# A change to a kernel

A Trainium2 kernel in raw Bass. Each change is traced through the code before it is run; then its result is given, and at the end why.

## The inputs

The reference program's inputs, by name, type and shape:

~~~text
x: float32 [64, 64, 256]
ctx_2048: float32 [64, 64, 256]
L0_xattn_Wn: float32 [64, 64]
L0_xattn_bn: float32 [64]
L0_xattn_Wm: float32 [64, 64]
L0_xattn_bm: float32 [64]
L0_xattn_Wl: float32 [64, 64]
L0_xattn_bl: float32 [64]
L0_xattn_Wo: float32 [64, 64]
L0_xattn_bo: float32 [64]
L1_xattn_ln1_scale: float32 [256]
L1_xattn_ln1_offset: float32 [256]
L1_xattn_wq1: float32 [256, 2048]
L1_xattn_bq1: float32 [2048]
L1_xattn_wk1: float32 [256, 2048]
L1_xattn_bk1: float32 [2048]
L1_xattn_wv1: float32 [256, 2048]
L1_xattn_bv1: float32 [2048]
L1_xattn_wo1: float32 [2048, 256]
L1_xattn_bo1: float32 [256]
L1_xattn_bias_k1: float32 [1, 1, 16, 128]
L1_xattn_bias_v1: float32 [1, 1, 16, 128]
L1_xattn_ln2_scale: float32 [256]
L1_xattn_ln2_offset: float32 [256]
L1_xattn_wq2: float32 [256, 2048]
L1_xattn_bq2: float32 [2048]
L1_xattn_wk2: float32 [256, 2048]
L1_xattn_bk2: float32 [2048]
L1_xattn_wv2: float32 [256, 2048]
L1_xattn_bv2: float32 [2048]
L1_xattn_wo2: float32 [2048, 256]
L1_xattn_bo2: float32 [256]
L1_xattn_bias_k2: float32 [1, 1, 16, 128]
L1_xattn_bias_v2: float32 [1, 1, 16, 128]
L1_xattn_ln_mlp_scale: float32 [256]
L1_xattn_ln_mlp_offset: float32 [256]
L1_xattn_w_fc1: float32 [256, 1024]
L1_xattn_b_fc1: float32 [1024]
L1_xattn_w_fc2: float32 [1024, 256]
L1_xattn_b_fc2: float32 [256]
~~~

## The kernel

This version passes the check below. Parts that the changes do not touch are left out, as marked.

~~~python
import concourse.bass as bass
from concourse import mybir
F32 = mybir.dt.float32
F32R = mybir.dt.float32r
ACT = mybir.ActivationFunctionType
ALU = mybir.AluOpType
AX = mybir.AxisListType
P = 128
BATCH, Q, D = 64, 64, 256
H, K, F = 16, 128, 1024
LAYERS = 2
TOK = 512
BLOCKS = BATCH * Q // TOK
PAIRS = TOK // P
DC = D // P
HG = 4
GROUPS = H // HG
SLOTS = GROUPS * PAIRS
# ... lines 19 to 25 left out
def projections(slot, last):
# ... lines 27 to 36 left out
    if last and slot >= 11:
# ... lines 38 to 43 left out
EARLY = {SLOTS: ("Q", 0, 1), SLOTS + 1: ("Q", 1, 1)}
# ... lines 45 to 58 left out
def block_plan(last):
    uses = [u for s in range(SLOTS) for part in projections(s, last) for u in part]
    return bank_plan(uses + (list(EARLY.values()) if last else []), len(PROLOGUE) % 2, PROLOGUE[-2:])
def first_block_plan():
    return bank_plan(FIRST_X + [("Q", 0, 0), ("Q", 1, 0)] + PROLOGUE, 0, [])
def split_now(slot, first, last):
    if first:
        return SLOT_SPLITS.get(slot, [])
    return [("q", slot - Q_SPLIT_SLOT)] if last and slot >= Q_SPLIT_SLOT else []
# ... lines 68 to 71 left out
def ge_apart(engine, sem, value, apart):
    engine.wait_ge(sem, value)
    engine.sem_inc(apart, 1)
class Space:
    def __init__(self, nc, at):
        self.nc, self.at = nc, at
    def put(self, name, shape, dtype=F32, at=None):
        size = 4
        for n in shape[1:]:
            size *= n
        if at is None:
            at = self.at
            self.at += (size + 31) // 32 * 32
        t = self.nc.alloc_sbuf_tensor_at(name, shape, dtype, offset=at)
        t_at = at
        return t, t_at
def build(nc, x, ctx, zw, zb, weights, rows, ln, bo, b2, out):
    base = (nc.sbuf_base + 31) // 32 * 32
    sp = Space(nc, base)
    w_hi, w_lo, w_raw, w_at = {}, {}, {}, {}
    PIECE = DC * HG * K
    for n in "qkvo":
        w_hi[n], w_at[n] = sp.put("w_hi_" + n, [P, GROUPS, PIECE], F32R)
        w_lo[n], lo_at = sp.put("w_lo_" + n, [P, GROUPS, PIECE], F32R)
        w_raw[n], _ = sp.put("w_raw_" + n, [P, GROUPS, PIECE], F32, lo_at)
    q_sb, shared_at = sp.put("q_sb", [P, 2, HG, TOK])
    k_sb, _ = sp.put("k_sb", [P, 2, HG, 2 * PAIRS, KEYS])
    v_sb, v_at = sp.put("v_sb", [P, PAIRS, HG * K])
    rows_sb, _ = sp.put("rows_sb", [P, K], F32, v_at + 2 * HG * K * 4)
    h_hi, _ = sp.put("h_hi", [P, DC, TOK], F32R)
    h_lo, _ = sp.put("h_lo", [P, DC, TOK], F32R)
    c_hi, _ = sp.put("c_hi", [P, DC, TOK], F32R)
    c_lo, shared_end = sp.put("c_lo", [P, DC, TOK], F32R)
    shared_end += DC * TOK * 4
    x_st, _ = sp.put("x_st", [P, PAIRS, D])
    kv_st, _ = sp.put("kv_st", [P, PAIRS, D])
    ln_bc, _ = sp.put("ln_bc", [P, 2, D])
    s_sb, _ = sp.put("s_sb", [P, HG, KEYS])
# ... lines 110 to 121 stand in the diff
    st6, _ = sp.put("st6", [P, PAIRS, 6])
    mv, _ = sp.put("mv", [P, PAIRS, 2])
    rstd, _ = sp.put("rstd", [P, PAIRS])
    mhalf, _ = sp.put("mhalf", [P, PAIRS])
    assert sp.at <= nc.sbuf_usable_end, (sp.at, nc.sbuf_usable_end)
    bq_c, bk_c, bkey_c = prm[:, 0:H], prm[:, H:2 * H], prm[:, 2 * H:3 * H]
    zs = Space(nc, shared_at)
    z_x, _ = zs.put("z_x", [P, ZX, D])
    z_s, _ = zs.put("z_s", [P, ZS, D])
    z_o, _ = zs.put("z_o", [P, 2, D], F32, w_at["o"] + 3 * PIECE * 4)
    z_v, _ = zs.put("z_v", [P, 2, 2, P])
    z_xn, _ = zs.put("z_xn", [P, D])
    z_sn, _ = zs.put("z_sn", [P, D])
    z_mn, _ = zs.put("z_mn", [P, 2, D])
    z_mm, _ = zs.put("z_mm", [P, D])
    z_p, _ = zs.put("z_p", [P, 2, 2, 2, D])
    z_pt, _ = zs.put("z_pt", [P, 2, 2, D])
    z_w, _ = zs.put("z_w", [P, 4, P])
    z_wt, _ = zs.put("z_wt", [P, 4, P])
    z_b, _ = zs.put("z_b", [P, 4])
    z_c, _ = zs.put("z_c", [P, 1])
    z_st6, _ = zs.put("z_st6", [P, 2, 6])
    z_mv, _ = zs.put("z_mv", [P, 2, 2, 2])
    z_rs, _ = zs.put("z_rs", [P, 2, 2])
    z_nmx, _ = zs.put("z_nmx", [P, 2, 2])
    z_sum, _ = zs.put("z_sum", [P, 2, 2])
    z_rc, _ = zs.put("z_rc", [P, 2, 2])
    assert zs.at <= v_at + 2 * HG * K * 4
    g_hi, _ = sp.put("g_hi", [P, FT, TOK], F32R, w_at["k"])
    g_lo, _ = sp.put("g_lo", [P, FT, TOK], F32R, w_at["k"] + 16384)
    g_raw, _ = sp.put("g_raw", [P, 4, TOK], F32, w_at["v"])
    b2_bc, _ = sp.put("b2_bc", [P, D], F32, w_at["v"] + 8192)
    ps_pr = [nc.alloc_psum_tensor(f"ps_pr{i}", [P, 512], F32) for i in range(2)]
    ps_l = nc.alloc_psum_tensor("ps_l", [P, 2, 512], F32)
    ps_t = nc.alloc_psum_tensor("ps_t", [P, 512], F32)
    ps_c = nc.alloc_psum_tensor("ps_c", [P, 512], F32)
    ps_o = [nc.alloc_psum_tensor(f"ps_o{i}", [P, 512], F32) for i in range(2)]
    scr = nc.dram_tensor("x_scratch", (3 * BLOCKS, TOK, D), F32, kind="Internal").ap()
    names = """apart_dve apart_pool ident_ok consts_ok
    z_wld z_wt_mm z_wt_ev z_wl_mm z_wl_ev z_bias z_zero z_ld0 z_ld1 z_ld2 z_ld3 z_so0 z_so1
    z_st z_mvd z_eps z_rsd z_norm_x z_norm_s z_s1 z_vmm z_m_ev z_v_ev z_l z_nmx_ok z_exp z_rec z_normd z_t z_pt_ev0 z_pt_ev1 z_pv z_outd
# ... lines 163 to 169 stand in the diff
    z_ld = [S.z_ld0, S.z_ld1, S.z_ld2, S.z_ld3]
    z_so = [S.z_so0, S.z_so1]
    z_pt_ev = [S.z_pt_ev0, S.z_pt_ev1]
    w_ld = {"q": S.wq_ld, "k": S.wk_ld, "v": S.wv_ld, "o": S.wo_ld}
    w_hi_ok = {"q": S.wq_hi, "k": S.wk_hi, "v": S.wv_hi, "o": S.wo_hi}
    w_ok = {"q": S.wq_ok, "k": S.wk_ok, "v": S.wv_ok, "o": S.wo_ok}
    tok = lambda a: a.rearrange("(j p) d -> p j d", p=P)
    xp = x.rearrange("(i p) d -> i p d", p=P)
    cp = ctx.rearrange("(i p) d -> i p d", p=P)
    cb = ctx.rearrange("(b t) d -> b t d", t=TOK)
    ob = out.rearrange("(b t) d -> b t d", t=TOK)
    sp_pairs = scr.rearrange("b (j p) d -> (b j) p d", p=P)
    def evac_of(use, gb):
        kind, idx, nxt = use
        sem = {"Q": S.q_ev, "K": S.k_ev, "V": S.v_ev, "X": S.x_ev}[kind]
        return sem, (gb + nxt) * (4 if kind == "X" else SLOTS) + idx + 1
    with nc.Block() as block:
        @block.sync
        def _(e):
            def load_piece(n, group, stage):
                src = weights[4 * stage + "qkvo".index(n)].rearrange("p (g c) -> p g c", g=GROUPS)
                e.dma_start(w_raw[n][:, group, :], src[:, group, :]).then_inc(w_ld[n], 16)
            def load_w(n, stage):
                for group in range(GROUPS):
                    load_piece(n, group, stage)
            def load_rows(stage):
                e.dma_start(rows_sb[0:5 * H, :], rows[stage]).then_inc(S.rows_ld, 16)
# ... lines 197 to 203 stand in the diff
            def z_store(i, r):
                e.wait_ge(S.z_outd, i + 1)
                e.dma_start(sp_pairs[i], z_o[:, r % 2, :]).then_inc(z_so[r % 2], 16)
            z_load(0, 0)
            for half in range(2):
                r = slice(64 * half, 64 * half + 64)
                e.dma_start(z_w[r, :, r], zw.rearrange("n p c -> p n c")).then_inc(S.z_wld, 16)
                e.dma_start(z_b[r, :], zb).then_inc(S.z_wld, 16)
            for k in range(1, ZS):
# ... lines 213 to 219 stand in the diff
                z_load(i, i)
            for i in range(ZX):
                z_store(i, i)
                z_load(i + ZAHEAD, i + ZAHEAD)
                for n in range(2):
                    load_piece("qkvo"[i // 2], 2 * (i % 2) + n, 0)
            with e.Fori(1, ZPAIRS // ZX - 1) as g:
                for r in range(ZX):
                    z_store(g * ZX + r, r)
                    z_load(g * ZX + (r + ZAHEAD), r + ZAHEAD)
            for k in range(2):
                e.wait_ge(z_so[k], 16 * PAIRS // 2)
            e.dma_start(x_st[:], tok(scr[0])).then_inc(S.x_ld, 16)
            e.dma_start(kv_st[:], tok(cb[0])).then_inc(S.kv_ld, 16)
            for i in range(ZPAIRS - ZX, ZPAIRS):
                z_store(i, i)
                if i + ZAHEAD < ZPAIRS:
                    z_load(i + ZAHEAD, i + ZAHEAD)
            for k in range(2):
                e.wait_ge(z_so[k], 16 * ZPAIRS // 2)
            def store_out(gb):
                e.wait_ge(S.xout_done, gb + 1)
# ... lines 242 to 253 left out
            for layer in range(LAYERS):
                g0 = layer * BLOCKS
                gl = g0 + BLOCKS - 1
                sp_block(g0, layer == 0, 1)
                with e.Fori(1, BLOCKS - 1) as b:
                    sp_block(b + g0, False, b + 1)
                e.wait_ge(S.xh_done, gl + 1)
                load_ln(layer + 1)
                sp_block(gl, False, 0)
                e.wait_ge(S.q_mm, (gl + 1) * SLOTS)
                load_w("q", layer + 1)
                if layer + 1 < LAYERS:
                    e.wait_ge(S.k_mm, (gl + 1) * SLOTS)
                    load_w("k", layer + 1)
                e.wait_ge(S.v_mm, (gl + 1) * SLOTS)
                if layer + 1 < LAYERS:
                    load_w("v", layer + 1)
                else:
                    e.dma_start(b2_bc[:], b2.partition_broadcast(P)).then_inc(S.m_bld, 16)
                e.wait_ge(S.pv_done, gl * SLOTS + (SLOTS - 1))
                load_rows(layer + 1)
# ... lines 275 to 281 stand in the diff
                e.dma_start(kv_st[:], tok(scr[b + m0])).then_inc(S.m_xld, 16)
            e.wait_ge(S.x_mm, m0 * 4 + 4)
            m_load(1)
            store_out(m0 - 1)
            e.wait_ge(S.x_st_ok, m0 * 16)
            e.dma_start(x_st[:], tok(scr[m0])).then_inc(S.m_rld, 16)
            def m_store(b):
                e.wait_ge(S.m_out, b * 2 + 2)
                e.dma_start(tok(ob[b]), x_st[:]).then_inc(S.m_sto, 16)
                e.wait_ge(S.m_sto, b * 16 + 16)
            def m_residual(b):
                m_store(b - 1)
                e.dma_start(x_st[:], tok(scr[b + m0])).then_inc(S.m_rld, 16)
            with e.Fori(1, BLOCKS - 1) as b:
                e.wait_ge(S.m_x, b * 2)
                m_load(b + 1)
                m_residual(b)
            m_residual(BLOCKS - 1)
            m_store(BLOCKS - 1)
        @block.gpsimd
# ... lines 302 to 313 stand in the diff
                k, par = r % ZS, r % 2
                ge_apart(e, S.z_mvd, i + 1, S.apart_pool)
                e.tensor_scalar(z_rs[:, par, :], z_mv[:, par, :, 1], EPS, None, ALU.add).then_inc(S.z_eps, 1)
                e.wait_ge(S.z_eps, i + 1)
                e.tensor_tensor(z_rs[:, par, :], z_rs[:, par, :], mhalf[:, 0:2], ALU.pow).then_inc(S.z_rsd, 1)
                ge_apart(e, S.z_rsd, i + 1, S.apart_pool)
                if not (isinstance(i, int) and i == 0):
                    ge_apart(e, S.z_s1, i, S.apart_pool)
                e.tensor_scalar(z_sn[:], z_s[:, k, :], z_mv[:, par, 1, 0:1], z_rs[:, par, 1:2], ALU.subtract, ALU.mult).then_inc(S.z_norm_s, 1)
            def rstd_of(n):
                ge_apart(e, S.mv_done, n, S.apart_pool)
                e.tensor_scalar(rstd[:], mv[:, :, 1], EPS, None, ALU.add).then_inc(S.eps_done, 1)
                e.wait_ge(S.eps_done, n)
                e.tensor_tensor(rstd[:], rstd[:], mhalf[:], ALU.pow).then_inc(S.rs_done, 1)
            def affine(n):
                e.wait_ge(S.xn_done, n)
                e.tensor_tensor(x_st[:], x_st[:], ln_bc[:, 0:1, :].to_broadcast([P, PAIRS, D]), ALU.mult).then_inc(S.aff_done, 1)
                e.wait_ge(S.aff_done, n)
                e.tensor_tensor(x_st[:], x_st[:], ln_bc[:, 1:2, :].to_broadcast([P, PAIRS, D]), ALU.add).then_inc(S.xh_done, 1)
            def bias_columns(hg):
                par = hg % 2
                e.tensor_copy(k_sb[:, par, :, :, Q], bkey_c[:, HG * hg:HG * hg + HG].unsqueeze(2)
                              .to_broadcast([P, HG, 2 * PAIRS])).then_inc(S.bias_col, 1)
            def split_low(n, group, stage):
                e.wait_ge(w_hi_ok[n], stage * GROUPS + (group + 1))
                if group:
                    e.wait_ge(w_ok[n], stage * GROUPS + group)
# ... lines 341 to 351 stand in the diff
                    bias_columns(hg)
                    splits(range(0, 5) if hg == 1 else range(5, 8))
                rstd_of(gb + 2)
                ge_apart(e, S.qk_done, gb * SLOTS + PAIRS * 2, S.apart_pool)
                bias_columns(3)
                if last:
                    e.wait_ge(S.lnb_ld, layer * 16 + 32)
                affine(gb + 2)
# ... lines 360 to 366 stand in the diff
                for r in range(2, 2 + ZS):
                    z_normalise(g * ZS + r, r)
            rstd_of(1)
            for i in range(ZPAIRS - 2, ZPAIRS):
                z_normalise(i, i)
            e.wait_ge(S.lnb_ld, 16)
            affine(1)
            for group in range(GROUPS):
                split_low("q", group, 0)
            with e.Fori(0, LAYERS) as layer:
                g0 = layer * BLOCKS
                ge_apart(e, S.prm_ok, layer + 1, S.apart_pool)
                bias_columns(0)
                pool_block(g0, True, False, layer)
                with e.Fori(1, BLOCKS - 1) as b:
                    pool_block(b + g0, False, False, layer)
                pool_block(g0 + (BLOCKS - 1), False, True, layer)
            def m_norm(n):
                ge_apart(e, S.m_mv, n, S.apart_pool)
                e.tensor_scalar(rstd[:], mv[:, :, 1], EPS, None, ALU.add).then_inc(S.m_eps, 1)
                e.wait_ge(S.m_eps, n)
                e.tensor_tensor(rstd[:], rstd[:], mhalf[:], ALU.pow).then_inc(S.m_rs, 1)
                e.wait_ge(S.m_xn, n)
                e.tensor_tensor(kv_st[:], kv_st[:], ln_bc[:, 0:1, :].to_broadcast([P, PAIRS, D]), ALU.mult).then_inc(S.m_aff, 1)
                e.wait_ge(S.m_aff, n)
                e.tensor_tensor(kv_st[:], kv_st[:], ln_bc[:, 1:2, :].to_broadcast([P, PAIRS, D]), ALU.add).then_inc(S.m_xh, 1)
            def m_residual(n):
                e.wait_ge(S.m_rld, n * 16)
                e.tensor_tensor(x_st[:], x_st[:], b2_bc[:].unsqueeze(1).to_broadcast([P, PAIRS, D]), ALU.add).then_inc(S.m_res, 1)
# ... lines 396 to 401 left out
        def _(e):
            def z_exp(i, par, b):
                e.wait_ge(S.z_nmx_ok, i * 2 + (b + 1))
                for tc in range(2):
                    ins = e.activation(z_p[:, par, b, tc, :], ps_l[:, b, 256 * tc:256 * tc + 256], ACT.Exp,
                                       bias=z_nmx[:, b, tc:tc + 1], accum_out=z_sum[:, b, tc:tc + 1])
                ins.then_inc(S.z_exp, 1)
            def z_ptev(i):
                e.wait_ge(S.z_t, i * 2 + 2)
                e.activation(z_pt[:, 1].rearrange("p a t -> p (a t)"), ps_c[:], ACT.Copy).then_inc(S.z_pt_ev1, 1)
            def z_evac_m(i):
                e.wait_ge(S.z_s1, i + 1)
                for b in range(2):
                    r = slice(64 * b, 64 * b + 64)
                    e.activation(z_mn[r, b, :], ps_pr[0][r, 0:256], ACT.Identity, bias=z_b[r, 0:1])
                e.activation(z_mm[:], ps_pr[0][:, 256:512], ACT.Identity, bias=z_b[:, 1:2]).then_inc(S.z_m_ev, 1)
            def z_evac_v(i, k, first=False):
                e.wait_ge(S.z_vmm, i + 1)
                if not first:
                    e.wait_ge(S.z_pv, i - 1)
                e.activation(z_v[:, k].rearrange("p a b -> p (a b)"), ps_pr[1][:, 0:256], ACT.Copy).then_inc(S.z_v_ev, 1)
            e.wait_ge(S.z_wt_mm, 1)
            e.activation(z_wt[:].rearrange("p a b -> p (a b)"), ps_pr[0][:], ACT.Copy).then_inc(S.z_wt_ev, 1)
# ... lines 425 to 431 stand in the diff
            first_plan = first_block_plan()
            def split_high(n, group, stage):
                if group == 0:
                    e.wait_ge(w_ld[n], (stage + 1) * 16 * GROUPS)
                e.activation(w_hi[n][:, group, :], w_raw[n][:, group, :], ACT.Copy).then_inc(w_hi_ok[n], 1)
            def evac(use, bank, gb):
                kind, idx, nxt = use
                n = gb + nxt
                if kind == "Q":
                    e.wait_ge(S.q_mm, n * SLOTS + (idx + 1))
                    e.activation(q_sb[:, idx // HG % 2, idx % HG, :], ps_pr[bank][:], ACT.Identity,
                                 bias=bq_c[:, idx:idx + 1]).then_inc(S.q_ev, 1)
                elif kind == "K":
                    e.wait_ge(S.k_mm, n * SLOTS + (idx + 1))
                    e.activation(k_sb[:, idx // HG % 2, idx % HG, :, 0:Q], ps_pr[bank][:].rearrange("p (a c) -> p a c", c=Q),
                                 ACT.Identity, bias=bk_c[:, idx:idx + 1]).then_inc(S.k_ev, 1)
                elif kind == "X":
                    dst = h_hi if idx < 2 else c_hi
                    t = 256 * (idx % 2)
                    e.wait_ge(S.x_mm, n * 4 + (idx + 1))
                    e.activation(dst[:, :, t:t + 256], ps_pr[bank][:].rearrange("p (c t) -> p c t", c=DC), ACT.Copy).then_inc(S.x_hi_ev, 1)
# ... lines 453 to 473 left out
                evac(u, first_plan[u][0], 0)
            def act_slot(gb, s, first, last, layer, plan, uses, work=True):
                B = gb * SLOTS
                def exponentials():
                    if work:
                        e.wait_ge(S.sub_done, B + (s + 1))
                        e.activation(s_sb[:], s_sb[:], ACT.Exp, scale=SCALE).then_inc(S.exp_done, 1)
                sparse = last and s >= SPARSE
                if not sparse:
                    exponentials()
                    for u in uses[0]:
                        evac(u, plan[u][0], gb)
                if not (first and s == 0):
                    e.wait_ge(S.t_done, B + s)
                    if not (first and s == 1):
                        e.wait_ge(S.pv_done, B + (s - 1))
                    e.activation(pt_sb[:], ps_t[:], ACT.Copy).then_inc(S.pt_ev, 1)
                if sparse:
                    exponentials()
                if not (first and s == 0):
# ... lines 494 to 500 stand in the diff
                    e.wait_ge(S.pv_done, B + s)
                    if not (first and s == 1):
                        e.wait_ge(S.o_done, B + (s - 1))
                    e.activation(cx_hi[:], ps_c[:], ACT.Copy).then_inc(S.cxhi_done, 1)
                for u in uses[2]:
                    evac(u, plan[u][0], gb)
                for n, group in split_now(s, first, last):
                    split_high(n, group, layer + 1 if last else layer)
            def act_block(gb, first, last, layer):
                for s in range(SLOTS):
                    act_slot(gb, s, first, last, layer, plans[last], projections(s, last))
            with e.Fori(0, LAYERS) as layer:
                g0 = layer * BLOCKS
                for n, group in TOP_SPLITS:
                    split_high(n, group, layer)
                e.wait_ge(S.prm_ok, layer + 1)
                for u in [("Q", 0, 0), ("Q", 1, 0)] + PROLOGUE:
                    evac(u, first_plan[u][0], g0)
                    if u in PROLOGUE_SPLITS:
                        split_high(*PROLOGUE_SPLITS[u], layer)
                act_block(g0, True, False, layer)
                with e.Fori(1, BLOCKS - 1) as b:
                    act_block(b + g0, False, False, layer)
                act_block(g0 + (BLOCKS - 1), False, True, layer)
                act_slot(g0 + (BLOCKS - 1), SLOTS, False, True, layer, None, [[], [], []], work=False)
            def m_xhi(b, i):
                e.wait_ge(S.m_x, b * 2 + (i - 1))
                e.activation(h_hi[:, :, 256 * i:256 * i + 256], ps_pr[i][:].rearrange("p (c t) -> p c t", c=DC), ACT.Copy).then_inc(S.m_xhi, 1)
            def m_gelu(b, first):
                for j in range(FT):
                    if first and j < 2:
                        e.wait_ge(S.q_mm, LAYERS * BLOCKS * SLOTS + (j + 1))
# ... lines 533 to 538 left out
                    e.activation(g_hi[:, j, :], g_raw[:, j % 4, :], ACT.Copy).then_inc(S.m_ghi, 1)
# ... lines 540 to 546 left out
        def _(e):
            for half in range(2):
                e.memset(z_w[64 * half:64 * half + 64, :, 64 * (1 - half):64 * (1 - half) + 64], 0.0).then_inc(S.z_zero, 1)
            def z_stats(g, r):
# ... lines 551 to 555 left out
                ge_apart(e, S.z_st, i + 1, S.apart_dve)
                e.bn_aggr(z_mv[:, par, 0, :], z_st6[:, 0, :])
                e.bn_aggr(z_mv[:, par, 1, :], z_st6[:, 1, :]).then_inc(S.z_mvd, 1)
            def z_normalise(g, r):
# ... lines 560 to 562 left out
                e.tensor_scalar(z_xn[:], z_x[:, k, :], z_mv[:, par, 0, 0:1], z_rs[:, par, 0:1], ALU.subtract, ALU.mult).then_inc(S.z_norm_x, 1)
# ... lines 564 to 582 left out
            plans = {last: block_plan(last) for last in (False, True)}
            first_plan = first_block_plan()
            def evac(use, bank, gb):
                kind, idx, nxt = use
                n = gb + nxt
                if kind == "V":
                    e.wait_ge(S.v_mm, n * SLOTS + (idx + 1))
                    e.tensor_copy(v_sb[:, idx % PAIRS, :], ps_pr[bank][:]).then_inc(S.v_ev, 1)
                elif kind == "X":
# ... lines 592 to 594 left out
                    e.tensor_tensor(lo[:, :, t:t + 256], ps_pr[bank][:].rearrange("p (c t) -> p c t", c=DC),
                                    hi[:, :, t:t + 256].bitcast(F32), ALU.subtract).then_inc(S.x_ev, 1)
            def ln_stats(gb, p):
# ... lines 598 to 600 left out
                if p == PAIRS - 1:
                    ins.then_inc(S.st_done, 1)
            def ln_mean(gb):
                ge_apart(e, S.st_done, gb + 1, S.apart_dve)
                for p in range(PAIRS):
                    ins = e.bn_aggr(mv[:, p, :], st6[:, p, :])
                ins.then_inc(S.mv_done, 1)
            def ln_normalise(gb):
                e.wait_ge(S.rs_done, gb + 1)
                for p in range(PAIRS):
                    ins = e.tensor_scalar(x_st[:, p, :], x_st[:, p, :], mv[:, p, 0:1], rstd[:, p:p + 1], ALU.subtract, ALU.mult)
                ins.then_inc(S.xn_done, 1)
            def parameters(stage):
                e.wait_ge(S.rows_t, stage + 1)
                e.tensor_copy(prm[:], ps_t[:, 0:5 * H]).then_inc(S.prm_ok, 1)
            def split_low(n, group, stage):
                e.wait_ge(w_hi_ok[n], stage * GROUPS + (group + 1))
                e.tensor_tensor(w_lo[n][:, group, :], w_raw[n][:, group, :], w_hi[n][:, group, :].bitcast(F32), ALU.subtract).then_inc(w_ok[n], 1)
# ... lines 619 to 643 left out
            for i in range(ZPAIRS - 5, ZPAIRS):
                if i == ZPAIRS - 4:
                    for p in range(PAIRS):
# ... lines 647 to 659 left out
            def x_out(gb):
                e.wait_ge(S.fin_done, gb + 1)
# ... lines 662 to 665 left out
                ins.then_inc(S.xout_done, 1)
# ... lines 667 to 669 left out
            def dve_slot(gb, s, first, last, layer, plan, uses, work=True):
                B = gb * SLOTS
                if work:
                    hg, p = s // PAIRS, s % PAIRS
# ... lines 674 to 679 left out
                    for b in range(2):
                        r = slice(64 * b, 64 * b + 64)
                        top = mx[r, :].rearrange("p (a h) -> p a h", a=2).unsqueeze(3).to_broadcast([64, 2, 2, KEYS])
                        ins = e.tensor_tensor(s_sb[r, :, :].rearrange("p (a h) c -> p a h c", a=2), logits(b), top, ALU.subtract)
                    ins.then_inc(S.sub_done, 1)
                if s == 1 and not first:
                    x_out(gb - 1)
                if work:
                    e.wait_ge(S.exp_done, B + (s + 1))
                    e.reduce_sum(sm, s_sb[:], AX.X).then_inc(S.sum_done, 1)
                    e.wait_ge(S.sum_done, B + (s + 1))
                    e.reciprocal(rc, sm).then_inc(S.rec_done, 1)
                    e.wait_ge(S.rec_done, B + (s + 1))
                    if not (first and s == 0):
                        e.wait_ge(S.t_done, B + s)
                    for b in range(2):
                        r = slice(64 * b, 64 * b + 64)
                        e.tensor_tensor(p_sb[r, :, 64 * b:64 * b + 64], s_sb[r, :, 0:Q],
                                        rc[r, :].unsqueeze(2).to_broadcast([64, HG, Q]), ALU.mult)
                    if s == 0 and not first:
                        e.wait_ge(S.pbt_done, gb)
                    e.tensor_tensor(pb_sb[:, p, HG * hg:HG * hg + HG], s_sb[:, :, Q], rc, ALU.mult).then_inc(S.norm_done, 1)
                late = [u for u in uses[1] if u == ("V", s + 3, 0)]
# ... lines 703 to 708 stand in the diff
                for u in late + uses[2]:
# ... lines 710 to 716 stand in the diff
                    elif s == 8:
                        ln_mean(gb + 1)
                    elif s == 9:
                        ln_normalise(gb + 1)
            def dve_block(gb, first, last, layer):
                for s in range(SLOTS):
                    dve_slot(gb, s, first, last, layer, plans[last], projections(s, last))
            with e.Fori(0, LAYERS) as layer:
                g0 = layer * BLOCKS
                for n, group in TOP_SPLITS:
                    split_low(n, group, layer)
                e.memset(lmat[:], 0.0).then_inc(S.l_zero, 1)
                e.wait_ge(S.l_zero, layer + 1)
                e.wait_ge(S.prm_ok, layer + 1)
                e.tensor_tensor(lmat[:].rearrange("p h c -> p (h c)")[:, 0:H * (H + 1):H + 2],
                                prm[:, 3 * H:4 * H], prm[:, 4 * H:5 * H], ALU.subtract)
                e.tensor_copy(lmat[:, :, H], prm[:, 4 * H:5 * H]).then_inc(S.lmat_ok, 1)
                for u in PROLOGUE:
                    evac(u, first_plan[u][0], g0)
                    if u in PROLOGUE_SPLITS:
                        split_low(*PROLOGUE_SPLITS[u], layer)
# ... lines 738 to 740 left out
                gl = g0 + (BLOCKS - 1)
                dve_block(gl, False, True, layer)
                dve_slot(gl, SLOTS, False, True, layer, None, [[], [], []], work=False)
                parameters(layer + 1)
                x_out(gl)
            def m_stats(b):
                e.wait_ge(S.m_xld, b * 16)
                for p in range(PAIRS):
                    ins = e.bn_stats(st6[:, p, :], kv_st[:, p, :])
                ins.then_inc(S.m_st, 1)
                ge_apart(e, S.m_st, b, S.apart_dve)
                for p in range(PAIRS):
                    ins = e.bn_aggr(mv[:, p, :], st6[:, p, :])
                ins.then_inc(S.m_mv, 1)
            def m_normalise(b):
                e.wait_ge(S.m_rs, b)
                for p in range(PAIRS):
                    ins = e.tensor_scalar(kv_st[:, p, :], kv_st[:, p, :], mv[:, p, 0:1], rstd[:, p:p + 1], ALU.subtract, ALU.mult)
                ins.then_inc(S.m_xn, 1)
            def m_xlo(b):
                for i in range(2):
                    t = 256 * i
                    e.wait_ge(S.m_xhi, b * 2 + (i - 1))
                    e.tensor_tensor(h_lo[:, :, t:t + 256], ps_pr[i][:].rearrange("p (c t) -> p c t", c=DC),
                                    h_hi[:, :, t:t + 256].bitcast(F32), ALU.subtract).then_inc(S.m_xlo, 1)
            def m_split(b, j):
                e.wait_ge(S.m_ghi, b * FT + (j + 1))
                e.tensor_tensor(g_lo[:, j, :], g_raw[:, j % 4, :], g_hi[:, j, :].bitcast(F32), ALU.subtract).then_inc(S.m_glo, 1)
# ... lines 769 to 794 left out
        def _(e):
# ... lines 796 to 798 left out
            for n in range(4):
                ins = e.transpose(ps_pr[0][:, P * n:P * n + P], z_w[:, n, :], ident[:])
# ... lines 801 to 825 left out
            def z_transposes(i, par, first):
                for b in range(2):
# ... lines 828 to 830 left out
                    dst = ps_t if b == 0 else ps_c
                    for sc in range(2):
                        for tc in range(2):
                            o = 256 * sc + P * tc
                            ins = e.transpose(dst[:, o:o + P], z_p[:, par, b, tc, P * sc:P * sc + P], ident[:])
# ... lines 836 to 847 left out
            plans = {last: block_plan(last) for last in (False, True)}
# ... lines 849 to 855 left out
            def cols(n, c, idx):
                o = HG * K * c + K * (idx % HG)
                return w_hi[n][:, idx // HG, o:o + K], w_lo[n][:, idx // HG, o:o + K]
            def project(use, plan, gb, layer=None):
# ... lines 860 to 866 left out
                group = idx // HG
                if kind in "QKV" and idx % HG == 0 and layer is not None:
                    e.wait_ge(w_ok[kind.lower()], layer * GROUPS + (group + 1))
                if kind == "X":
# ... lines 871 to 875 left out
                    for c in range(DC):
                        for j in range(2):
                            o = 256 * c + P * j
                            ins = e.transpose(ps_pr[bank][:, o:o + P], src[:, 2 * (idx % 2) + j, P * c:P * c + P], ident[:])
# ... lines 880 to 887 left out
                else:
                    if idx == 0:
                        e.wait_ge(S.x_ev, n * 4 + 4)
                    t = slice(P * (idx % PAIRS), P * (idx % PAIRS) + P)
                    three(dst, [((c_hi[:, c, t], c_lo[:, c, t]), (w_hi["v"][:, group, HG * K * c:HG * K * c + HG * K], w_lo["v"][:, group, HG * K * c:HG * K * c + HG * K])) for c in range(DC)], S.v_mm)
            def transpose_rows(stage):
                e.wait_ge(S.rows_ld, stage * 16 + 16)
                e.transpose(ps_t[:, 0:5 * H], rows_sb[0:5 * H, :], ident[0:5 * H, 0:5 * H]).then_inc(S.rows_t, 1)
# ... lines 896 to 926 left out
            def o_slot(gb, s, first, layer):
                hg, p = s // PAIRS % GROUPS, s % PAIRS
                B = gb * SLOTS
                if p == 0 and layer is not None:
                    e.wait_ge(S.wo_ok, layer * GROUPS + (hg + 1))
                e.wait_ge(S.cxlo_done, B + (s + 1))
                if s == 0 and not first:
                    e.wait_ge(S.xout_done, gb)
                dst = ps_o[p // 2][:, D * (p % 2):D * (p % 2) + D]
                for hh in range(HG):
                    col = slice(P * hh, P * hh + P)
                    for n, (a, b) in enumerate(((cx_hi, w_hi["o"]), (cx_hi, w_lo["o"]), (cx_lo, w_hi["o"]))):
                        ins = e.matmul(dst, a[:, col], b[:, hg, D * hh:D * hh + D], start=(hg == 0 and p % 2 == 0 and hh == 0 and n == 0),
                                       stop=False, skip_group_check=True)
                ins.then_inc(S.o_done, 1)
            def pe_slot(gb, s, first, plan, uses, layer=None, next_layer=None, work=True, sparse=False):
                B = gb * SLOTS
                hg, p, par = s // PAIRS, s % PAIRS, s // PAIRS % 2
                if work:
                    if p == 0:
                        e.wait_ge(S.q_ev, B + (PAIRS * hg + HG))
                        e.wait_ge(S.k_ev, B + (PAIRS * hg + HG))
                        e.wait_ge(S.bias_col, gb * GROUPS + (hg + 1))
                    if not (first and s == 0):
                        e.wait_ge(S.sub_done, B + s)
                    for hh in range(HG):
                        o = 2 * KEYS * (hh % 2)
                        ins = e.matmul(ps_l[:, hh // 2, o:o + 2 * KEYS], q_sb[:, par, hh, P * p:P * p + P],
                                       k_sb[:, par, hh, 2 * p:2 * p + 2, :].rearrange("p a c -> p (a c)"), start=True, stop=True)
                    ins.then_inc(S.qk_done, 1)
                def output_part():
# ... lines 958 to 963 stand in the diff
                        ins.then_inc(S.fin_done, 1)
                if not sparse:
                    output_part()
                for u in uses[0]:
                    project(u, plan, gb, next_layer if u[2] else layer)
                if not (first and s == 0) and s <= SLOTS:
                    e.wait_ge(S.norm_done, B + s)
                    if not (first and s == 1):
                        e.wait_ge(S.pt_ev, B + (s - 1))
                    for hh in range(HG):
                        ins = e.transpose(ps_t[:, P * hh:P * hh + P], p_sb[:, hh, :], ident[:])
                    ins.then_inc(S.t_done, 1)
# ... lines 976 to 999 stand in the diff
                    if s % SLOTS == 0:
                        e.wait_ge(S.pbt_ev, gb + s // SLOTS)
                    pp = (s - 1) % PAIRS
                    for hh in range(HG):
                        col = slice(P * hh, P * hh + P)
                        ins = e.matmul(ps_c[:, col], v_sb[:, pp, K * hh:K * hh + K], pt_sb[:, col], start=True, stop=True)
                    ins.then_inc(S.pv_done, 1)
                for u in uses[2]:
                    project(u, plan, gb, next_layer if u[2] else layer)
            def pe_block(gb, first, last, layer=None):
                for s in range(SLOTS):
                    pe_slot(gb, s, first, plans[last], projections(s, last), layer, sparse=last and s >= SPARSE)
            with e.Fori(0, LAYERS) as layer:
                g0 = layer * BLOCKS
                for u in PROLOGUE:
                    project(u, first_plan, g0, layer)
                pe_block(g0, True, False, layer)
                with e.Fori(1, BLOCKS - 1) as b:
                    pe_block(b + g0, False, False)
                gl = g0 + (BLOCKS - 1)
                pe_block(gl, False, True)
                pe_slot(gl, SLOTS, False, plans[True], [[EARLY[SLOTS]], [], []], next_layer=layer + 1, work=False, sparse=True)
                e.wait_ge(S.pt_ev, gl * SLOTS + SLOTS)
                transpose_rows(layer + 1)
                pe_slot(gl, SLOTS + 1, False, plans[True], [[EARLY[SLOTS + 1]], [], []], next_layer=layer + 1, work=False, sparse=True)
# ... lines 1025 to 1030 left out
            def m_transposes(b, i):
# ... lines 1032 to 1034 left out
                for c in range(DC):
                    for j in range(2):
                        o = 256 * c + P * j
                        ins = e.transpose(ps_pr[i][:, o:o + P], kv_st[:, 2 * i + j, P * c:P * c + P], ident[:])
                ins.then_inc(S.m_x, 1)
            def m_fc2(b, p, tiles):
                t = slice(P * p, P * p + P)
                for j in tiles:
                    w2 = [w["q"][:, 2 + j // HG, D * (j % HG):D * (j % HG) + D] for w in (w_hi, w_lo)]
                    for n, (g, w) in enumerate(((g_hi, w2[0]), (g_hi, w2[1]), (g_lo, w2[0]))):
                        ins = e.matmul(ps_o[p // 2][:, D * (p % 2):D * (p % 2) + D], g[:, j, t], w,
# ... lines 1046 to 1048 left out
            def m_block(b, first, last):
                for j in range(2 if first else 0, FT):
                    m_fc1(b, j)
                if first:
                    e.wait_ge(S.xout_done, LAYERS * BLOCKS)
# ... lines 1054 to 1060 left out
                for p in range(1, PAIRS):
                    if p == (2 if first else 1) and not last:
# ... lines 1063 to 1070 left out
def kernel(**inputs):
# ... lines 1072 to 1077 left out
    heads = lambda n: w(n).reshape(H, K)
    grouped = lambda m: m.reshape(DC, P, -1, HG * K).transpose(1, 2, 0, 3).reshape(P, -1)
    by_rows = lambda m: m.reshape(-1, P, D).transpose(1, 0, 2).reshape(P, -1)
    arrays = {
        "x": a["x"].reshape(BATCH * Q, D),
        "ctx": a["ctx_2048"].reshape(BATCH * Q, D),
        "zw": np.stack([z("Wn"), z("Wm"), z("Wl"), z("Wo")]),
        "zb": np.stack([z("bn"), z("bm"), z("bl"), z("bo")], axis=1),
# ... lines 1086 to 1088 left out
        "rows": np.stack([np.concatenate([heads(f"{n}{i}") for n in ("bq", "bk", "bias_k", "bias_v", "bv")]) for i in (1, 2)]
                         + [np.concatenate([w("b_fc1").reshape(FT, P), np.zeros((5 * H - FT, P), np.float32)])]),
        "ln": np.stack([np.stack([w(f"{n}_scale"), w(f"{n}_offset")]) for n in ("ln1", "ln2", "ln_mlp")]),
        "bo": np.stack([w("bo1"), w("bo2")]),
# ... lines 1093 to 1097 left out
    out = nc.dram_tensor("out", (BATCH * Q, D), F32, kind="ExternalOutput").ap()
    build(nc, out=out, **args)
    r = run_bass_kernel_spmd(nc, [arrays], core_ids=[0])
    return r.results[0]["out"].reshape(BATCH, Q, D)
~~~

## The check

Each version is built for the chip and then run in the instruction-level simulator with its race detector on. The run must end, and the outputs must be finite and agree with the reference within bounds. A version can fail by a data race, a semaphore race, a deadlock, NaN or inf, wrong values, a read of memory that it has not written, or a refusal by the build. The simulator fills memory that was never written with NaN and refuses most reads of bytes that still belong to an earlier tile.

## Change 1, to the kernel above

~~~diff
--- before.py
+++ after.py
@@ -110,12 +110,14 @@
     p_sb, _ = sp.put("p_sb", [P, HG, P])
     pt_sb, pt_at = sp.put("pt_sb", [P, HG * P])
     lmat, _ = sp.put("lmat", [P, H, H + 1], F32, pt_at)
-    cx_hi, _ = sp.put("cx_hi", [P, HG * P], F32R)
+    cx_hi, cx_at = sp.put("cx_hi", [P, HG * P], F32R)
+    bo_row, _ = sp.put("bo_row", [1, D], F32, cx_at)
     cx_lo, _ = sp.put("cx_lo", [P, HG * P], F32R)
     ident, _ = sp.put("ident", [P, P])
-    pbt_sb, _ = sp.put("pbt_sb", [P, TOK])
-    bw_sb, _ = sp.put("bw_sb", [P, D])
-    pb_sb, _ = sp.put("pb_sb", [P, PAIRS, H + 2])
+    pbt_sb, _ = sp.put("pbt_sb", [P, TOK], F32R)
+    bw_sb, _ = sp.put("bw_sb", [P, D], F32R)
+    pb_sb, _ = sp.put("pb_sb", [P, PAIRS, H + 1])
+    onehot, _ = sp.put("onehot", [1, H + 1])
     prm, _ = sp.put("prm", [P, 5 * H])
     small, _ = sp.put("small", [P, 3, HG])
     mx, sm, rc = small[:, 0, :], small[:, 1, :], small[:, 2, :]
@@ -163,7 +165,7 @@
     wq_ld wk_ld wv_ld wo_ld wq_hi wk_hi wv_hi wo_hi wq_ok wk_ok wv_ok wo_ok rows_ld rows_t prm_ok l_zero lmat_ok bo_ld bw_mm bw_ok lnb_ld
     x_ld kv_ld res_ld x_st_ok st_done mv_done eps_done rs_done xn_done aff_done xh_done
     q_mm k_mm v_mm x_mm q_ev k_ev v_ev x_hi_ev x_ev bias_col qk_done max_done sub_done exp_done sum_done rec_done norm_done
-    t_done pt_ev pv_done cxhi_done cxlo_done o_done pbt_done pbt_ev fin_done xout_done
+    t_done pt_ev pv_done cxhi_done cxlo_done o_done pbt_done pbt_hi pbt_ev pbt_copied bw_hi fin_done xout_done
     m_bld m_xld m_rld m_sto m_st m_mv m_eps m_rs m_xn m_aff m_xh m_x m_xhi m_xlo
     m_fc1 m_gelu m_ghi m_glo m_fc2 m_res m_out""".split()
     S = type("Semaphores", (), {n: nc.alloc_semaphore(n) for n in names})
@@ -197,7 +199,7 @@
             def load_ln(stage):
                 e.dma_start(ln_bc[:], ln[stage].partition_broadcast(P)).then_inc(S.lnb_ld, 16)
             def load_bo(layer):
-                e.dma_start(bw_sb[H + 1:H + 2, :], bo[layer:layer + 1, :]).then_inc(S.bo_ld, 16)
+                e.dma_start(bo_row[:], bo[layer:layer + 1, :]).then_inc(S.bo_ld, 16)
             def z_load(i, r):
                 e.dma_start(z_x[:, r % ZX, :], xp[i]).then_inc(z_ld[r % ZS], 16)
                 e.dma_start(z_s[:, r % ZS, :], cp[i]).then_inc(z_ld[r % ZS], 16)
@@ -213,7 +215,6 @@
                 z_load(k, k)
             load_ln(0)
             load_rows(0)
-            e.wait_ge(S.consts_ok, 7)
             load_bo(0)
             for i in range(ZS, ZAHEAD):
                 e.wait_ge(S.z_vmm, i - ZS + 1)
@@ -275,7 +276,6 @@
                 if layer + 1 < LAYERS:
                     e.wait_ge(S.o_done, (gl + 1) * SLOTS)
                     load_w("o", layer + 1)
-                    e.wait_ge(S.fin_done, gl + 1)
                     load_bo(layer + 1)
             m0 = LAYERS * BLOCKS
             def m_load(b):
@@ -302,12 +302,14 @@
         def _(e):
             e.memset(ident[:], 0.0).then_inc(S.consts_ok, 1)
             e.memset(p_sb[:], 0.0).then_inc(S.consts_ok, 1)
-            e.memset(pbt_sb[:], 0.0).then_inc(S.consts_ok, 1)
-            e.memset(bw_sb[:], 0.0).then_inc(S.consts_ok, 1)
+            e.memset(pbt_sb[:].bitcast(F32), 0.0).then_inc(S.consts_ok, 1)
+            e.memset(bw_sb[:].bitcast(F32), 0.0).then_inc(S.consts_ok, 1)
+            e.memset(onehot[:], 0.0).then_inc(S.consts_ok, 1)
             e.memset(pb_sb[:], 1.0).then_inc(S.consts_ok, 1)
             e.memset(mhalf[:], -0.5).then_inc(S.consts_ok, 1)
             e.memset(z_mn[:], 0.0).then_inc(S.consts_ok, 1)
-            e.wait_ge(S.consts_ok, 7)
+            e.wait_ge(S.consts_ok, 8)
+            e.memset(onehot[:, H:H + 1], 1.0).then_inc(S.consts_ok, 1)
             e.affine_select(out=ident[:], in_=ident[:], compare_op=ALU.not_equal, fill=1.0, base=0,
                             pattern=[[-1, P]], channel_multiplier=1).then_inc(S.ident_ok, 1)
             def z_normalise(i, r):
@@ -341,11 +343,17 @@
                 if n == "o" and group == 0:
                     e.wait_ge(S.bw_mm, stage + 1)
                 e.tensor_tensor(w_lo[n][:, group, :], w_raw[n][:, group, :], w_hi[n][:, group, :].bitcast(F32), ALU.subtract).then_inc(w_ok[n], 1)
+            def copy_bias_probabilities(n):
+                ge_apart(e, S.pbt_hi, n, S.apart_pool)
+                e.tensor_copy(pbt_sb[64:64 + H + 1, :], pbt_sb[0:H + 1, :]).then_inc(S.pbt_copied, 1)
+                ge_apart(e, S.pbt_copied, n, S.apart_pool)
             def pool_block(gb, first, last, layer):
                 def splits(slots):
                     for s in slots:
                         for n, group in split_now(s, first, last):
                             split_low(n, group, layer + 1 if last else layer)
+                if not first:
+                    copy_bias_probabilities(gb)
                 for hg in (1, 2):
                     if not (first and hg == 1):
                         ge_apart(e, S.qk_done, gb * SLOTS + PAIRS * (hg - 1), S.apart_pool)
@@ -360,7 +368,10 @@
                 if not last:
                     ge_apart(e, S.qk_done, gb * SLOTS + PAIRS * 3, S.apart_pool)
                     bias_columns(0)
-                splits(range(8, SLOTS + 1))
+                splits(range(8, SLOTS))
+                if last:
+                    copy_bias_probabilities(gb + 1)
+                splits(range(SLOTS, SLOTS + 1))
             for i in range(2):
                 z_normalise(i, i)
             with e.Fori(0, ZPAIRS // ZS - 1) as g:
@@ -425,7 +436,7 @@
             e.wait_ge(S.z_wl_mm, 1)
             e.activation(z_wt[:, 2, :], ps_pr[1][:, 0:128], ACT.Copy).then_inc(S.z_wl_ev, 1)
             e.activation(z_c[:], ps_pr[1][:, 128:129], ACT.Identity, bias=z_b[:, 3:4]).then_inc(S.z_bias, 1)
-            e.wait_ge(S.consts_ok, 7)
+            e.wait_ge(S.consts_ok, 9)
             z_evac_m(0)
             z_evac_v(0, 0, True)
             plans = {last: block_plan(last) for last in (False, True)}
@@ -494,7 +505,7 @@
                     if s in (0, SLOTS):
                         nb = gb if s == 0 else gb + 1
                         e.wait_ge(S.pbt_done, nb)
-                        e.activation(pbt_sb[0:H + 2, :], ps_c[0:H + 2, :], ACT.Copy).then_inc(S.pbt_ev, 1)
+                        e.activation(pbt_sb[0:H + 1, :], ps_c[0:H + 1, :], ACT.Copy).then_inc(S.pbt_hi, 1)
                 for u in uses[1]:
                     evac(u, plan[u][0], gb)
                 if not (first and s == 0):
@@ -703,6 +714,9 @@
                 for u in uses[0] + uses[1]:
                     if u not in late:
                         evac(u, plan[u][0], gb)
+                if s % SLOTS == 0 and not (first and s == 0):
+                    e.wait_ge(S.pbt_hi, gb + s // SLOTS)
+                    e.tensor_tensor(pbt_sb[32:32 + H + 1, :], ps_c[0:H + 1, :], pbt_sb[0:H + 1, :].bitcast(F32), ALU.subtract).then_inc(S.pbt_ev, 1)
                 if not (first and s == 0):
                     e.wait_ge(S.cxhi_done, B + s)
                     e.tensor_tensor(cx_lo[:], ps_c[:], cx_hi[:].bitcast(F32), ALU.subtract).then_inc(S.cxlo_done, 1)
@@ -710,7 +724,10 @@
                     evac(u, plan[u][0], gb)
                 if first and s == 0:
                     e.wait_ge(S.bw_mm, layer + 1)
-                    e.tensor_copy(bw_sb[0:H + 1, :], ps_c[0:H + 1, 0:D]).then_inc(S.bw_ok, 1)
+                    e.tensor_copy(bw_sb[0:H + 1, :], ps_c[0:H + 1, 0:D]).then_inc(S.bw_hi, 1)
+                    e.wait_ge(S.bw_hi, layer + 1)
+                    e.tensor_copy(bw_sb[32:32 + H + 1, :], ps_c[0:H + 1, 0:D])
+                    e.tensor_tensor(bw_sb[64:64 + H + 1, :], ps_c[0:H + 1, 0:D], bw_sb[0:H + 1, :].bitcast(F32), ALU.subtract).then_inc(S.bw_ok, 1)
                 if work:
                     if 4 <= s < 8:
                         ln_stats(gb + 1, s - 4)
@@ -958,6 +975,7 @@
                     if not (first and s < 2):
                         o_slot(gb if s >= 2 else gb - 1, s - 2 if s >= 2 else s + 14, first, layer)
                     if s == SLOTS + 1 or (s == 1 and not first):
+                        e.wait_ge(S.pbt_copied, gb + s // SLOTS)
                         for pp in range(PAIRS):
                             ins = e.matmul(ps_o[pp // 2][:, D * (pp % 2):D * (pp % 2) + D], pbt_sb[:, P * pp:P * pp + P], bw_sb[:],
                                            start=False, stop=True, skip_group_check=True)
@@ -976,24 +994,24 @@
                 if s % SLOTS == 0 and not (first and s == 0):
                     e.wait_ge(S.cxlo_done, B + (s - 1))
                     for pp in range(PAIRS):
-                        ins = e.transpose(ps_c[0:H + 2, P * pp:P * pp + P], pb_sb[:, pp, :], ident[:])
+                        ins = e.transpose(ps_c[0:H + 1, P * pp:P * pp + P], pb_sb[:, pp, :], ident[:])
                     ins.then_inc(S.pbt_done, 1)
                 if sparse:
                     output_part()
                 for u in uses[1]:
                     project(u, plan, gb, next_layer if u[2] else layer)
                 if first and s == 0:
+                    e.wait_ge(S.bo_ld, layer * 16 + 16)
                     e.wait_ge(S.lmat_ok, layer + 1)
                     e.wait_ge(S.wo_ld, (layer + 1) * 16 * GROUPS)
                     for k in range(2):
                         e.wait_ge(z_so[k], 16 * ZPAIRS // 2)
                     for h in range(H):
                         ins = e.matmul(ps_c[0:H + 1, 0:D], lmat[:, h, :], w_raw["o"][:, h // HG, D * (h % HG):D * (h % HG) + D],
-                                       start=(h == 0), stop=(h == H - 1))
-                    ins.then_inc(S.bw_mm, 1)
+                                       start=(h == 0), stop=False)
+                    e.matmul(ps_c[0:H + 1, 0:D], onehot[:], bo_row[:], start=False, stop=True).then_inc(S.bw_mm, 1)
                 if first and s == 1:
                     e.wait_ge(S.bw_ok, layer + 1)
-                    e.wait_ge(S.bo_ld, layer * 16 + 16)
                 if not (first and s == 0) and s <= SLOTS:
                     e.wait_ge(S.pt_ev, B + s)
                     e.wait_ge(S.v_ev, B + s)
~~~

### Trace

1. The diff, hunk by hunk.
- Allocation: `bo_row` [1, D] is placed at `cx_at`, on the bytes of `cx_hi`; `pbt_sb` and `bw_sb` become F32R; `pb_sb` shrinks to H + 1 = 17 columns; `onehot` [1, 17] is new.
- New semaphores: `pbt_hi`, `pbt_copied`, `bw_hi`.
- Sync: `load_bo` targets `bo_row`; the waits `consts_ok >= 7` and `fin_done >= gl + 1` ahead of it are removed.
- GpSimd: `onehot` memsets, `consts_ok` counts; `copy_bias_probabilities` writes `pbt_sb[64:81]`.
- ScalarE: waits for `consts_ok >= 9`; the `pbt_sb[0:17]` copy now raises `pbt_hi`.
- VectorE: low part into `pbt_sb[32:49]`, raising `pbt_ev`; `bw_sb` filled at rows 0, 32 and 64.
- TensorE: final matmul waits on `pbt_copied`; transposes write 17 partitions; an extra matmul `onehot` x `bo_row`; the `bo_ld` wait moves to slot 0.

2. `consts_ok`. Eight memsets increment it: `ident`, `p_sb`, `pbt_sb`, `bw_sb`, `onehot`, `pb_sb`, `mhalf`, `z_mn`. GpSimd waits for 8, then `onehot[:, H:H + 1]` brings it to 9, the value ScalarE waits for. Both values have one way to be met. TensorE reads `onehot` after `lmat_ok`, from VectorE, far downstream of ScalarE's wait for 9. TensorE's preamble waits (lines 796 to 798) and any VectorE wait on `consts_ok` are left out.

3. Space. `onehot` adds 96 bytes (68 rounded to 32). `pb_sb` goes from 288 to 272 bytes, rounded to 288. `bo_row` takes an existing address. Growth is 96 bytes; the total cannot be formed because `KEYS` is left out.

4. `bo_row` against `cx_hi`, layer 0. The DMA writes 1024 bytes of partition 0 at `cx_at`. Removing `consts_ok >= 7` is harmless for `bw_sb`, which the DMA no longer writes. The only printed writer of `cx_hi` is ScalarE's copy, first in slot 1, after `pv_done >= B + 1`. That increment comes from a slot 1 matmul, behind the slot 0 matmul that reads `bo_row`. The Trainium skill, "TensorE: Matmul & The Clock Gate", states that matmuls start and end in program order, so the read ends first. The read itself follows `bo_ld >= 16`.

5. `bo_row`, layer 1. `load_bo(1)` follows `o_done >= (7 + 1) * 16 = 128`. The last `o_slot` reads `cx_hi` in its matmuls and waited for `cxlo_done >= 128`, which follows VectorE's read of `cx_hi` and ScalarE's last write. The DMA is therefore behind every access of layer 0. The removed `fin_done` wait guarded `bw_sb` only. TensorE waits for `bo_ld >= 32`. The next `cx_hi` write follows step 4's chain, and it rewrites all 128 partitions before any read.

6. `ps_c` in slot 0 of a middle block, gb = 3, B = 48. TensorE waits `cxlo_done >= 47`, transposes into `ps_c[0:17]`, raises `pbt_done` to 3. ScalarE copies, `pbt_hi` = 3. VectorE waits `pbt_hi >= 3`, reads the same bank afterwards, `pbt_ev` = 3. The PV matmuls overwrite `ps_c` after `pbt_ev >= 3`. ScalarE and VectorE never touch the bank together. For s = 16 of gb = 7 all counts are 8; in layer 1, gb = 8 is first and skips, gb = 9 waits for 9. The counts run on without a gap.

7. Does the new VectorE wait close a cycle? `pbt_done` needs `cxlo_done >= B - 1` and `norm_done >= B`, both from earlier VectorE slots, plus the bank waits of `project` for `uses[0]`, whose lines 860 to 866 are left out. VectorE's new wait stands after the evacuations of `uses[0] + uses[1]` and before `cxhi_done >= B + s`, which depends on `pv_done` and so on `pbt_ev`. The order is right: `pbt_ev` is raised before VectorE blocks on `cxhi_done`. The PV wait `v_ev >= B + s` at s = 0 asks for evacuations of the previous block.

8. GpSimd copy: is it issued in time? For gb = 3 it stands first in `pool_block`; the previous block's last wait was `qk_done >= 2 * 16 + 12`, long met. It waits `pbt_hi >= 3`; TensorE's slot 0 needs `bias_col >= 13` before that, raised by `bias_columns(0)` at the end of the previous `pool_block`. TensorE waits `pbt_copied >= 3` in slot 1, ahead of slot 4's need for `bias_columns(1)`. No cycle.

9. Last block, gb = 7. `splits(range(8, 16))` splits q groups before the copy. With `Q_SPLIT_SLOT` left out, the groups follow from `slot - Q_SPLIT_SLOT` with slot 16 the last: group 3 now comes after `copy_bias_probabilities(8)`. TensorE's slot 16 projects `("Q", 0, 1)`, group 0, before `pbt_done` = 8; group 0 was split earlier. ScalarE raises `pbt_hi` = 8 before its own slot 16 split. TensorE's slot 17 waits `pbt_copied >= 7 + 17 // 16 = 8`, which is met.

10. `pbt_sb` ordering. The final matmul in slot 1 reads rows 0:17, 32:49 and 64:81. `pbt_copied` covers ScalarE's and GpSimd's writes. VectorE's write is covered by slot 0's wait on `pbt_ev`, earlier in TensorE's stream; for slot 17, slot 16 holds that wait. The next writes follow `pbt_done` of the next block, behind the final matmuls in order. The next ScalarE write against GpSimd's read: `pbt_done` = 4 follows TensorE's wait `pbt_copied >= 3`. VectorE's read of rows 0:17 is covered through `pbt_ev`.

11. `bw_sb`. Three VectorE instructions write disjoint rows; the third reads rows 0:17 after `bw_hi >= layer + 1`. The middle copy has no increment. The Trainium skill, "PSUM — Partial Sum Buffer", calls VectorE's queue strict FIFO and says that engine-attached increments fire on completion; `bw_ok` is attached to the following engine instruction, the form `lmat_ok` also takes. In layer 1 the rewrite follows `bw_mm` = 2, behind layer 0's final matmuls. `ps_c` is next overwritten after `bw_ok`.

12. Operands. Each new VectorE instruction has one PSUM input and at most one SBUF input, starting at partition 0, with outputs starting at 32 or 64. GpSimd's copy is SBUF to SBUF, partition 0 to 64, F32R to F32R; the Trainium skill does not say whether this shifted copy is accepted. The extra matmul has K = 1, M = 17, N = 256, both fp32 at partition 0. It starts at the same partition and uses the same bank as the group it ends, with bits set by earlier matmuls, so it adds.

13. Values. The sum over rows is hi·bw_hi (0:17) + lo·bw_hi (32:49) + hi·bw_lo (64:81); other rows are zero from the memsets on both sides. `bo` now joins row 16 of `bw`. Is the multiplier of row 16 equal to 1? VectorE writes `pb_sb` columns `HG * hg:HG * hg + HG` only, at most column 15, so column 16 keeps the memset 1.0. Row 16 of `lmat` was already the constant term, so `bo` is added once per token.

14. Forecast. No printed line gives a certain fault: counts match, and the new waits form no cycle. The riskiest new access is the DMA into `bo_row` over `cx_hi`, closed by `e.wait_ge(S.o_done, (gl + 1) * SLOTS)` before it and the in-order matmul behind `pv_done` after it. The remaining risk is a build refusal, over the partition-shifted GpSimd copy, the bitcast memsets of F32R tensors or the 96 bytes. The version is expected to pass.

Verdict before the run: it passes the check (chance of passing: 66 in 100).

### Result

The version failed with a data race.

~~~text
RaceCondition: Serialization hazard (Pool instruction with Q7 core 4 writing SBUF partitions 64-79 then Pool instruction with Q7 core 0 writing SBUF partitions 64-79): the earlier instruction is Pool instruction #200 and engine Pool is only synchronized with Pool instructions through #199 when the current instruction issues; two Q7 cores both reading, or both writing, the same 16 SBUF partitions at the same time can corrupt data and hang the Pool engine (seen on trn2 hardware). Make the Pool engine wait for the earlier instruction's completion before it issues the current one.
Earlier instruction:
I-844 :  PL TensorTensor wait:S[wq_ok]>=R[Pool_tmp_835] out=[dt.float32r@w_lo_q_50_set+2048:[[4096, 128], [1, 1024]]] in=[dt.float32@w_raw_q_51_set+2048:[[4096, 128], [1, 1024]], dt.float32@w_hi_q_49_set+2048:[[4096, 128], [1, 1024]]] op=AluOpType.subtract  update:S[wq_ok]++1
Current instruction:
I-849 :  PL TensorCopy out=[dt.float32r@pbt_sb_80_set+32768:[[512, 17], [1, 512]]] in=[dt.float32r@pbt_sb_80_set:[[512, 17], [1, 512]]]  update:S[pbt_copied]++1
~~~

## Trying a fix

The message pairs Pool instruction #200, `split_low` on `w_lo_q` at offset 2048 (2 * 1024, so group 2), with the copy into `pbt_sb` at 32768 (64 * 512, so partition 64). Cores count from the operand's start partition: core 4 writes partitions 64-79 in the split, core 0 in the copy. The change put `copy_bias_probabilities(gb + 1)` straight after that split, and its `pbt_hi` wait says nothing of it; Pool is synchronized only through #199. In other blocks the last `bias_columns(0)` is covered: `pbt_hi` follows TensorE's `bias_col` wait. First-block splits are likely covered by TensorE's `w_ok` waits. The repair must wait for group 2's `wq_ok`, (layer + 1) * 4 + 3, before the last block's copy. Moving the copy behind group 3's split would tie it to group 3 instead.

~~~diff
--- before.py
+++ after.py
@@ -371,4 +371,5 @@
                 splits(range(8, SLOTS))
                 if last:
+                    e.wait_ge(S.wq_ok, (layer + 1) * GROUPS + 3)
                     copy_bias_probabilities(gb + 1)
                 splits(range(SLOTS, SLOTS + 1))
~~~

The wait stands before the separate `pbt_hi` wait, so group 2's split has completed when the copy issues. ScalarE splits group 2 before it raises `pbt_hi`, so no cycle forms, and group 3's increment comes after the wait on Pool itself. `pbt_copied` already parts the copy from group 3. No space is added. The main risk is a fault later in the run, in layer 1 or the final stage, that this stop hid; the counts there were followed and agree. Chance of passing: 87 in 100.

The patched version passed the check.

The run confirms that the added `wq_ok` wait removes the race and that no later fault stops the check; the patched version was not run on a chip. It cures the fault and keeps the copy on GpSimd, giving up its overlap with group 2's split. "The repair must wait for group 2's `wq_ok`" is too strong: issuing the copy from an engine other than GpSimd would also part the pair. The 3 must follow `Q_SPLIT_SLOT` if that moves. `SLOT_SPLITS`, which names the first block's splits, is left out, so the try's "likely covered" rests on lines that are not printed; for the check, the passing run bears it out.

## Why change 1 failed

Two Q7 cores must not both write, or both read, the same 16 partitions at once, even in different tensors: the rule comes from the message. The Trainium skill, "GPSIMD Engine Reference", confirms that consecutive Pool instructions do not order the cores. Before the change no printed GpSimd instruction shifted partitions. On trn2 such a meeting has been seen to corrupt data and hang the engine; whether it happens depends on timing.

The trace in hindsight. Step 12 left open whether the "shifted copy is accepted". It treated the shift as a question for the build only. The GPSIMD page warns that cores run ahead into the next instruction. The copy's output starts at partition 64 and the outputs of its GpSimd neighbours start at 0, so different cores write partitions 64 to 80. That called for a check of those neighbours.

Step 9 stood at the spot: "`splits(range(8, 16))` splits q groups before the copy". It placed group 3 after the copy, so group 2 came directly before it, but it tested only whether the waits could be met. Step 10 ordered accesses to `pbt_sb` bytes alone.

Step 14's "No printed line gives a certain fault" was false, and so was its "The remaining risk is a build refusal", since the copy was a race at run time. Step 13's "Row 16 of `lmat`" is column 16, `lmat[:, :, H]`. The counts in steps 2 and 6 hold.

To carry over. When a change adds a GpSimd compute instruction, or moves one, compare the start partitions of its operands with those of the GpSimd instructions before and after it, at every call site. Where two different cores would both write, or both read, the same 16 partitions, the later instruction must issue only after the completion of the earlier one has been awaited, directly or through a chain of waits, or after an explicit drain on GpSimd. This holds even when the two instructions touch different tensors.
